# Start-up zero fills on the Pool engine in the attention phase: their order and the waits between them

A Trainium2 kernel in raw Bass, reviewed for correctness before it was run.

## The reference

~~~python
import numpy as np
import jax
import jax.numpy as jnp
def _softmax(x, axis=-1):
    return jax.nn.softmax(x, axis=axis)
def _gelu(x):
    return jax.nn.gelu(x, approximate=True)
def _silu(x):
    return jax.nn.silu(x)
def _sigmoid(x):
    return jax.nn.sigmoid(x)
def _layernorm(x, axis=-1, eps=1e-05):
    m = jnp.mean(x, axis=axis, keepdims=True)
    v = jnp.var(x, axis=axis, keepdims=True)
    return (x - m) / jnp.sqrt(v + eps)
def _scatter_add(tgt, idx, src, axis=0):
    return tgt.at[idx].add(src)
def _segment_sum(src, seg, n):
    return jax.ops.segment_sum(src, seg, n)
kernel_name = 'mk_perceiver_d1_seqx_r4_bc1ea7'
def setup_inputs(seed: int=0):
    np.random.seed(seed)
    _w = jnp.asarray
    def _rec_inputs():
        import jax
        import jax.numpy as jnp
        _rk = jax.random.key(seed)
        x = 7.22e-05 + 1 * jax.random.normal(jax.random.fold_in(_rk, 1), (32, 64, 256), jnp.float32)
        _lenS = 64 - jax.random.randint(jax.random.fold_in(_rk, 7), (32,), 0, max(1, 64 // 4) + 1, jnp.int32)
        _lenS2 = 1601 - jax.random.randint(jax.random.fold_in(_rk, 8), (32,), 0, max(1, 1601 // 4) + 1, jnp.int32)
        _ctx_768P = jax.random.normal(jax.random.fold_in(_rk, 11), (32, 16, 192), jnp.float32)
        _ctx_768c = jax.random.dirichlet(jax.random.fold_in(_rk, 511), 0.3 * jnp.ones((16,), jnp.float32), (32, 1601))
        _ctx_768t = jnp.einsum('bsk,bkd->bsd', _ctx_768c, _ctx_768P)
        _ctx_768t = _ctx_768t * jax.lax.rsqrt(jnp.mean(jnp.square(_ctx_768t)) + 1e-12) * 0.953939
        ctx_768 = -7.36909e-05 + 0.999899 * (_ctx_768t + 0.3 * jax.random.normal(jax.random.fold_in(_rk, 611), (32, 1601, 192), jnp.float32))
        return (x, ctx_768)
    x, ctx_768 = _rec_inputs()
    def _L0_xattn_setup():
        import jax, jax.numpy as jnp
        import numpy as np
        NUM_HEADS = 16
        HEAD_DIM = 64
        INNER = NUM_HEADS * HEAD_DIM
        QUERY_DIM = 256
        CONTEXT_DIM = 192
        SCALE = HEAD_DIM ** (-0.5)
        key = jax.random.key(seed)
        ks = jax.random.split(key, 6)
        B, NQ, NKV = (8, 256, 512)
        query = jax.random.normal(ks[0], (B, NQ, QUERY_DIM), dtype=jnp.float32)
        context = jax.random.normal(ks[1], (B, NKV, CONTEXT_DIM), dtype=jnp.float32)
        w_q = jax.random.normal(ks[2], (QUERY_DIM, INNER), dtype=jnp.float32) * QUERY_DIM ** (-0.5)
        w_kv = jax.random.normal(ks[3], (CONTEXT_DIM, 2 * INNER), dtype=jnp.float32) * CONTEXT_DIM ** (-0.5)
        w_out = jax.random.normal(ks[4], (INNER, QUERY_DIM), dtype=jnp.float32) * INNER ** (-0.5)
        b_out = jax.random.normal(ks[5], (QUERY_DIM,), dtype=jnp.float32) * 0.01
        return {'query': query, 'context': context, 'w_q': w_q, 'w_kv': w_kv, 'w_out': w_out, 'b_out': b_out}
    _L0_xattn_all = _L0_xattn_setup()
    _L0_xattn_in = {k: v for k, v in _L0_xattn_all.items() if k in ('w_q', 'w_kv', 'w_out', 'b_out')}
    del _L0_xattn_all
    def _L0_attn_setup():
        import jax, jax.numpy as jnp
        import numpy as np
        H = 256
        B = 8
        T = 512
        key = jax.random.key(seed)
        ks = jax.random.split(key, 12)
        s = 1.0 / np.sqrt(H)
        return {'x': jax.random.normal(ks[0], (B, T, H), dtype=jnp.float32), 'time_decay': jax.random.normal(ks[1], (H,), dtype=jnp.float32) * 0.1, 'time_first': jax.random.normal(ks[2], (H,), dtype=jnp.float32) * 0.1, 'time_mix_key': jax.random.uniform(ks[3], (1, 1, H), dtype=jnp.float32), 'time_mix_value': jax.random.uniform(ks[4], (1, 1, H), dtype=jnp.float32), 'time_mix_receptance': jax.random.uniform(ks[5], (1, 1, H), dtype=jnp.float32), 'Wk': jax.random.normal(ks[6], (H, H), dtype=jnp.float32) * s, 'Wv': jax.random.normal(ks[7], (H, H), dtype=jnp.float32) * s, 'Wr': jax.random.normal(ks[8], (H, H), dtype=jnp.float32) * s, 'Wo': jax.random.normal(ks[9], (H, H), dtype=jnp.float32) * s, 'bo': jax.random.normal(ks[10], (H,), dtype=jnp.float32) * 0.01}
    _L0_attn_all = _L0_attn_setup()
    _L0_attn_in = {k: v for k, v in _L0_attn_all.items() if k in ('time_decay', 'time_first', 'time_mix_key', 'time_mix_value', 'time_mix_receptance', 'Wk', 'Wv', 'Wr', 'Wo', 'bo')}
    del _L0_attn_all
    def _L0_ffn_setup():
        import jax, jax.numpy as jnp
        import numpy as np
        B, S, D = (4, 512, 256)
        N_EXPERTS, EXPERT_SIZE = (16, 64)
        WIDTH = N_EXPERTS * EXPERT_SIZE
        key = jax.random.key(seed)
        k_x, k_w1, k_w2, k_g = jax.random.split(key, 4)
        x = jax.random.normal(k_x, (B, S, D), dtype=jnp.float32)
        w1 = jax.random.normal(k_w1, (D, WIDTH), dtype=jnp.float32) / np.sqrt(D).astype(np.float32)
        b1 = jnp.zeros((WIDTH,), dtype=jnp.float32)
        w2 = jax.random.normal(k_w2, (WIDTH, D), dtype=jnp.float32) / np.sqrt(WIDTH).astype(np.float32)
        b2 = jnp.zeros((D,), dtype=jnp.float32)
        return {'x': x, 'w1': w1, 'b1': b1, 'w2': w2, 'b2': b2}
    _L0_ffn_all = _L0_ffn_setup()
    _L0_ffn_in = {k: v for k, v in _L0_ffn_all.items() if k in ('w1', 'b1', 'w2', 'b2')}
    del _L0_ffn_all
    return {'x': x, 'ctx_768': ctx_768, 'L0_xattn_w_q': _L0_xattn_in['w_q'], 'L0_xattn_w_kv': _L0_xattn_in['w_kv'], 'L0_xattn_w_out': _L0_xattn_in['w_out'], 'L0_xattn_b_out': _L0_xattn_in['b_out'], 'L0_attn_time_decay': _L0_attn_in['time_decay'], 'L0_attn_time_first': _L0_attn_in['time_first'], 'L0_attn_time_mix_key': _L0_attn_in['time_mix_key'], 'L0_attn_time_mix_value': _L0_attn_in['time_mix_value'], 'L0_attn_time_mix_receptance': _L0_attn_in['time_mix_receptance'], 'L0_attn_Wk': _L0_attn_in['Wk'], 'L0_attn_Wv': _L0_attn_in['Wv'], 'L0_attn_Wr': _L0_attn_in['Wr'], 'L0_attn_Wo': _L0_attn_in['Wo'], 'L0_attn_bo': _L0_attn_in['bo'], 'L0_ffn_w1': _L0_ffn_in['w1'], 'L0_ffn_b1': _L0_ffn_in['b1'], 'L0_ffn_w2': _L0_ffn_in['w2'], 'L0_ffn_b2': _L0_ffn_in['b2']}
def reference(x, ctx_768, L0_xattn_w_q, L0_xattn_w_kv, L0_xattn_w_out, L0_xattn_b_out, L0_attn_time_decay, L0_attn_time_first, L0_attn_time_mix_key, L0_attn_time_mix_value, L0_attn_time_mix_receptance, L0_attn_Wk, L0_attn_Wv, L0_attn_Wr, L0_attn_Wo, L0_attn_bo, L0_ffn_w1, L0_ffn_b1, L0_ffn_w2, L0_ffn_b2):
    import jax
    import jax.numpy as jnp
    def _L0_xattn_ref(query, context, w_q, w_kv, w_out, b_out):
        import jax, jax.numpy as jnp
        import numpy as np
        NUM_HEADS = 16
        HEAD_DIM = 64
        INNER = NUM_HEADS * HEAD_DIM
        QUERY_DIM = 256
        CONTEXT_DIM = 192
        SCALE = HEAD_DIM ** (-0.5)
        B, NQ, _ = query.shape
        NKV = context.shape[1]
        q = query @ w_q
        kv = context @ w_kv
        k, v = jnp.split(kv, 2, axis=-1)
        q = q.reshape(B, NQ, NUM_HEADS, HEAD_DIM).transpose(0, 2, 1, 3)
        k = k.reshape(B, NKV, NUM_HEADS, HEAD_DIM).transpose(0, 2, 1, 3)
        v = v.reshape(B, NKV, NUM_HEADS, HEAD_DIM).transpose(0, 2, 1, 3)
        scores = jnp.einsum('bhqd,bhkd->bhqk', q, k) * SCALE
        attn = jax.nn.softmax(scores, axis=-1)
        out = jnp.einsum('bhqk,bhkd->bhqd', attn, v)
        out = out.transpose(0, 2, 1, 3).reshape(B, NQ, INNER)
        return out @ w_out + b_out
    def _L0_attn_ref(x, time_decay, time_first, time_mix_key, time_mix_value, time_mix_receptance, Wk, Wv, Wr, Wo, bo):
        import jax, jax.numpy as jnp
        import numpy as np
        H = 256
        B = 8
        T = 512
        shifted = jnp.pad(x, ((0, 0), (1, 0), (0, 0)))[:, :-1]
        k_in = x * time_mix_key + shifted * (1.0 - time_mix_key)
        v_in = x * time_mix_value + shifted * (1.0 - time_mix_value)
        r_in = x * time_mix_receptance + shifted * (1.0 - time_mix_receptance)
        k = jnp.einsum('bth,oh->bto', k_in, Wk)
        v = jnp.einsum('bth,oh->bto', v_in, Wv)
        r = jax.nn.sigmoid(jnp.einsum('bth,oh->bto', r_in, Wr))
        td = jnp.exp(-jnp.exp(time_decay))
        def step(carry, kv):
            num, den = carry
            k_t, v_t = kv
            e = jnp.exp(time_first + k_t)
            out_t = (num + e * v_t) / (den + e)
            ek = jnp.exp(k_t)
            return ((td * num + ek * v_t, td * den + ek), out_t)
        init = (jnp.zeros((x.shape[0], x.shape[2]), x.dtype), jnp.zeros((x.shape[0], x.shape[2]), x.dtype))
        _, wkv = jax.lax.scan(step, init, (k.transpose(1, 0, 2), v.transpose(1, 0, 2)))
        wkv = wkv.transpose(1, 0, 2)
        return jnp.einsum('bth,oh->bto', r * wkv, Wo) + bo
    def _L0_ffn_ref(x, w1, b1, w2, b2):
        import jax, jax.numpy as jnp
        import numpy as np
        B, S, D = (4, 512, 256)
        N_EXPERTS, EXPERT_SIZE = (16, 64)
        WIDTH = N_EXPERTS * EXPERT_SIZE
        h = jax.nn.relu(jnp.einsum('bsd,dw->bsw', x, w1) + b1)
        return jnp.einsum('bsw,wd->bsd', h, w2) + b2
    x = x + _L0_xattn_ref(_layernorm(x, axis=-1), ctx_768, L0_xattn_w_q, L0_xattn_w_kv, L0_xattn_w_out, L0_xattn_b_out)
    x = x + _L0_attn_ref(_layernorm(x, axis=-1), L0_attn_time_decay, L0_attn_time_first, L0_attn_time_mix_key, L0_attn_time_mix_value, L0_attn_time_mix_receptance, L0_attn_Wk, L0_attn_Wv, L0_attn_Wr, L0_attn_Wo, L0_attn_bo)
    x = x + _L0_ffn_ref(_layernorm(x, axis=-1), L0_ffn_w1, L0_ffn_b1, L0_ffn_w2, L0_ffn_b2)
    return x
_drawn_inputs = setup_inputs
def setup_inputs(seed=0):
    import zlib
    import numpy as np
    out = dict(_drawn_inputs(seed))
    spreads = {'L0_ffn_b1': (0.0, 0.1), 'L0_ffn_b2': (0.0, 0.1)}
    factors = {'L0_xattn_b_out': 5.668,
     'L0_attn_time_decay': 5.774,
     'L0_attn_time_first': 7.222,
     'L0_attn_bo': 6.587}
    for name, (base, spread) in spreads.items():
        noise = np.random.default_rng([zlib.crc32(name.encode()), seed]).standard_normal(out[name].shape)
        drawn = base * np.exp(spread * noise) if base else spread * noise
        out[name] = jnp.asarray(drawn.astype(out[name].dtype))
    for name, factor in factors.items():
        out[name] = (out[name] * factor).astype(out[name].dtype)
    return out
~~~

## The kernel before

This version failed with a data race:

~~~text
RaceCondition: Serialization hazard (Pool instruction with Q7 core 6 writing SBUF partitions 96-111 then Pool instruction with Q7 core 0 writing SBUF partitions 96-111): the earlier instruction is Pool instruction #12 and engine Pool is only synchronized with Pool instructions through #9 when the current instruction issues; two Q7 cores both reading, or both writing, the same 16 SBUF partitions at the same time can corrupt data and hang the Pool engine (seen on trn2 hardware). Make the Pool engine wait for the earlier instruction's completion before it issues the current one.
Earlier instruction:
I-2106 :  PL Memset out=[dt.float32@p2_stage_set+1601:[[2048, 128], [1, 1]]] mode=Const constant=0  update:S[p2_padded]++1
Current instruction:
I-2107 :  PL Memset out=[dt.float32@p2_raw_set+239616:[[2496, 32], [1, 2496]]] mode=Const constant=0  update:S[p2_padded]++1
~~~

Parts that the change does not touch are left out, as marked.

~~~python
import numpy as np
import concourse.bass as bass
from concourse import mybir
from contextlib import ExitStack
F32 = mybir.dt.float32
F32R = mybir.dt.float32r
ALU = mybir.AluOpType
ACT = mybir.ActivationFunctionType
AX = mybir.AxisListType
P = 128
NB, NQ, DM = 32, 64, 256
NKV, DC = 1601, 192
NH, DH = 16, 64
INNER = NH * DH
HQ = NH * NQ
TOK = NB * NQ
TT = TOK // P
DCB = DC - P
SCALE = DH ** -0.5
EPS = 1e-5
def bits(ap):
    return ap.bitcast(F32)
def identity(nc, pool, ident, ident_done):
    nc.gpsimd.memset(ident[:, :], 0.0).then_inc(ident_done, 1)
    pool.wait_ge(ident_done, 1)
    nc.gpsimd.affine_select(out=ident[:, :], in_=ident[:, :], compare_op=ALU.not_equal, fill=1.0,
                            base=0, pattern=[[-1, P]], channel_multiplier=1).then_inc(ident_done, 1)
def project_queries(nc, x, w_q, wkT, qk_dram):
    KB = DM // P
    NC, CT = 4, TOK // 4
    CB = CT // NQ
    HP = NH // 2
    NSTG = 4
    PPB = HP // NSTG
    with ExitStack() as ctx:
        sb = lambda name, shape, dt=F32: ctx.enter_context(nc.sbuf_tensor("p1_" + name, shape, dt))
        pb = lambda name, shape: ctx.enter_context(nc.psum_tensor("p1_" + name, shape, F32))
        sem = lambda name: ctx.enter_context(nc.semaphore("p1_" + name))
# ... lines 39 to 63 left out
        NT = NC * KB
        AHEAD = KB
# ... lines 66 to 81 left out
        @block.gpsimd
        def _(pool):
            identity(nc, pool, ident, ident_done)
            pool.wait_ge(wq_hi_done, 1)
            nc.gpsimd.tensor_tensor(wq_lo[:, :, :], wq[:, :, :], bits(wq_hi[:, :, :]), ALU.subtract).then_inc(wq_lo_done, 1)
            pool.wait_ge(wk_hi_done, 1)
            nc.gpsimd.tensor_tensor(wks_lo[:, :, :], wks[:, :, :], bits(wks_hi[:, :, :]), ALU.subtract).then_inc(wk_lo_done, 1)
        def evacuate(eng, scalar, c, j, first):
# ... lines 90 to 190 left out
                if not first and isinstance(c, int) and c == 1 and j == 0:
                    pe.wait_ge(tp_lo, NT)
                if not first or j >= 2:
                    pe.wait_ge(stack_lo, c * HP + (j - 1))
                terms = [(wh, xh, k) for k in range(KB) for wh, xh in ((wq_hi, xT_hi), (wq_lo, xT_hi), (wq_hi, xT_lo))]
                for n, (w, xv, k) in enumerate(terms):
                    last = nc.tensor.matmul(qp[j % 2][:, :], w[:, k, j * P:(j + 1) * P], xv[:, k, bass.ds(c * CT, CT)],
                                            start=n == 0, stop=n == len(terms) - 1)
                last.then_inc(q_ready, 1)
            def qk_pair(c, j, first):
                pe.wait_ge(stack_lo, c * HP + (j + 1))
                if first and j == 0:
                    pe.wait_ge(wk_lo_done, 1)
                for r in range(2):
                    s = stack[:, j % 2, r, :]
                    if not first or j >= 1:
                        pe.wait_ge(evac_act, c * NH + (2 * (j - 1) + r + 1))
                        pe.wait_ge(evac_dve, c * NH + (2 * (j - 1) + r + 1))
                    h = 2 * j + r
                    for n, w in enumerate((wks_hi, wks_lo)):
                        nc.tensor.matmul(ap[r][:, :], w[:, h, 0:P], s, start=n == 0, stop=n == 1)
                    for n, w in enumerate((wks_hi, wks_lo)):
                        last = nc.tensor.matmul(bp[r][:, :], w[:, h, P:DC], s, start=n == 0, stop=n == 1)
                    last.then_inc(qk_ready, 1)
            def chunk(c, first, last):
                for j in range(HP):
                    if first and j + AHEAD < NT:
                        transposes(j + AHEAD)
                    if j + 1 < HP:
                        q_pair(c, j + 1, first)
                    elif not last:
                        q_pair(c + 1, 0, False)
                    qk_pair(c, j, first)
            for n in range(AHEAD):
                transposes(n)
            q_pair(0, 0, True)
            chunk(0, True, False)
            with pe.Fori(1, NC - 1) as c:
                chunk(c, False, False)
            chunk(NC - 1, False, True)
def newton_rstd(nc, dve, std, std_done):
    nc.vector.reciprocal(std[:, 2, :], std[:, 1, :]).then_inc(std_done, 1)
    dve.wait_ge(std_done, 2)
    nc.vector.tensor_tensor(std[:, 2, :], std[:, 2, :], std[:, 0, :], ALU.mult).then_inc(std_done, 1)
    dve.wait_ge(std_done, 3)
    nc.vector.tensor_tensor(std[:, 1, :], std[:, 1, :], std[:, 2, :], ALU.add).then_inc(std_done, 1)
    dve.wait_ge(std_done, 4)
    nc.vector.reciprocal(std[:, 2, :], std[:, 1, :]).then_inc(std_done, 1)
    dve.wait_ge(std_done, 5)
    nc.vector.tensor_scalar(std[:, 3, :], std[:, 2, :], 2.0, None, ALU.mult).then_inc(std_done, 1)
    dve.wait_ge(std_done, 6)
def attend(nc, ctx_in, ctxT_in, qk_dram, o_dram):
    G, R = 4, 32
    KT = -(-NKV // P)
    GK = KT * R
    PW = G * GK
    LG = (NKV - (G - 1) * GK) // R
    SB = HQ // P
    STEPS = SB * NB
    SPB = 2
    SPP = SPB * SB
    PPB = SB // 2
    LAG = 4
    OB = DC // R
    CW = NKV + NKV % 2
    CHALF = [(0, 802), (802, CW)]
    EDGE = (CW - 2 * 512) // 4 * 2
    CHUNKS = [(0, EDGE), (EDGE, EDGE + 512), (EDGE + 512, EDGE + 1024), (EDGE + 1024, CW)]
    S0 = 512 - EDGE
    MID = EDGE + 512
    THALF = [(0, 7), (7, KT)]
    MOVES = 16 * G * G
    with ExitStack() as ctx:
        sb = lambda name, shape, dt=F32: ctx.enter_context(nc.sbuf_tensor("p2_" + name, shape, dt))
        pb = lambda name, shape: ctx.enter_context(nc.psum_tensor("p2_" + name, shape, F32))
        sem = lambda name: ctx.enter_context(nc.semaphore("p2_" + name))
        raw = sb("raw", [P, KT, DC])
        stage = sb("stage", [P, 2 * HQ])
        nat = [sb(f"nat{i}", [P, KT, 2 * DC], F32R) for i in range(2)]
        ct_hi = [sb(f"ct_hi{i}", [P, 2, CW], F32R) for i in range(2)]
        ct_lo = [sb(f"ct_lo{i}", [P, CW], F32R) for i in range(2)]
        q_hi = [sb(f"q_hi{i}", [P, 2, HQ], F32R) for i in range(2)]
        q_lo = [sb(f"q_lo{i}", [P, 2, HQ], F32R) for i in range(2)]
        prob = sb("prob", [P, PW])
        turned = sb("turned", [P, 4, PW])
        landed = sb("landed", [P, 4, G, KT, R])
        pt_hi, pt_lo = sb("pt_hi", [P, KT, G, R], F32R), sb("pt_lo", [P, KT, G, R], F32R)
        part, o_q = sb("part", [P, DC]), sb("o_q", [P, DC])
        o_t = sb("o_t", [P, OB, SB, R])
        halfmax, negmax = sb("halfmax", [P, 2, 2]), sb("negmax", [P, 2])
        rowsum, rowtot, rinv = sb("rowsum", [P, 2, 2]), sb("rowtot", [P, 2]), sb("rinv", [P, SB])
        scores = pb("scores", [P, 2048])
        acc = [pb(f"acc{i}", [P, 512]) for i in range(2)]
        raw_in, ct_a_in, ct_b_in, qk_in = sem("raw_in"), sem("ct_a_in"), sem("ct_b_in"), sem("qk_in")
        padded = sem("padded")
        ct_a_hi_done, ct_a_done = sem("ct_a_hi_done"), sem("ct_a_done")
        ct_b_hi_done, ct_b_done = sem("ct_b_hi_done"), sem("ct_b_done")
        q_hi_done, q_done = sem("q_hi_done"), sem("q_done")
        nat_hi_done, nat_done = sem("nat_hi_done"), sem("nat_done")
        left_ready, scores_ready = sem("left_ready"), sem("scores_ready")
        halfmax_done, max_done = sem("halfmax_done"), sem("max_done")
        exp_left, exp_done = sem("exp_left"), sem("exp_done")
        rowtot_done, rinv_done = sem("rowtot_done"), sem("rinv_done")
        turned_done = sem("turned_done")
        moved = [sem("moved0"), sem("moved1")]
        pt_hi_done, pt_lo_done = sem("pt_hi_done"), sem("pt_lo_done")
        acc_ready, part_done, acc_read, o_done = sem("acc_ready"), sem("part_done"), sem("acc_read"), sem("o_done")
        stored = [sem("stored0"), sem("stored1")]
        block = ctx.enter_context(nc.Block())
        first_a = turned[:, 0, 0:CW]
        first_q = turned[:, 1:3, :].rearrange("p s n -> p (s n)")[:, 0:2 * HQ].rearrange("p (k n) -> p k n", n=HQ)
        first_b = turned[:, 3, 0:CW]
        stage_q = stage[:, :].rearrange("p (k n) -> p k n", n=HQ)
        by_step = lambda t: t.rearrange("p (i s x) -> p s i x", s=SB, x=R)
        stepped = lambda t: t.rearrange("p (s i x) -> p s i x", i=G, x=R)
        by_tile = lambda slot, t0, t1: landed[:, slot, :, t0:t1, :].rearrange("p i t x -> p t i x")
        def passes(eng, body):
            body(0, True, False)
            with eng.Fori(1, NB // SPB - 1) as r:
                body(r, False, False)
            body(NB // SPB - 1, False, True)
        @block.sync
        def _(sp):
            def load_raw(n):
                src = ctx_in[bass.ds(n, 1), :, :].rearrange("a k c -> (a k) c")
                for g in range(G):
                    tiles = KT if g < G - 1 else LG
                    rows = src[g * GK:g * GK + tiles * R, :].rearrange("(t x) c -> x t c", x=R)
                    sp.dma_start(raw[g * R:(g + 1) * R, 0:tiles, :], rows).then_inc(raw_in, 16)
                tail = (G - 1) * GK + LG * R
                sp.dma_start(raw[(G - 1) * R:(G - 1) * R + NKV - tail, LG, :], src[tail:NKV, :]).then_inc(raw_in, 16)
            def load_ct_a(n, dst=stage):
                src = ctxT_in[bass.ds(n, 1), :, :].rearrange("a c k -> (a c) k")
                sp.dma_start(dst[:, 0:NKV], src[0:P, :]).then_inc(ct_a_in, 16)
            def load_ct_b(n, dst=stage):
                src = ctxT_in[bass.ds(n, 1), :, :].rearrange("a c k -> (a c) k")
                sp.dma_start(dst[0:DCB, 0:NKV], src[P:DC, :]).then_inc(ct_b_in, 16)
                sp.dma_start(dst[DCB:P, 0:NKV], src[P:DC, :]).then_inc(ct_b_in, 16)
            def load_qk(n, dst=stage_q):
                src = qk_dram[bass.ds(n, 1), :, :].rearrange("a c n -> (a c) n")
                sp.dma_start(dst[:, 0, :], src[0:P, :]).then_inc(qk_in, 16)
                sp.dma_start(dst[0:DCB, 1, :], src[P:DC, :]).then_inc(qk_in, 16)
                sp.dma_start(dst[DCB:P, 1, :], src[P:DC, :]).then_inc(qk_in, 16)
            def move(m, par, fresh):
                sp.wait_ge(turned_done, m * 2 + 2)
                if not fresh:
                    sp.wait_ge(pt_lo_done, m * 4 - 4)
                slots = slice(2 * par, 2 * par + 2)
                for i in range(G):
                    for g in range(G):
                        dst = landed[g * R:(g + 1) * R, slots, i, :, :].rearrange("p s t x -> p s (t x)")
                        sp.dma_start(dst, turned[i * R:(i + 1) * R, slots, g * GK:(g + 1) * GK]).then_inc(moved[par], 16)
            def store(b, half):
                sp.wait_ge(o_done, b * SB + (half + 1) * (SB // 2))
                w = SB // 2
                dst = o_dram[bass.ds(b, 1), :, :].rearrange("a (k x) (i n) -> i x (a k) n", x=R, i=G)
                for i in range(G):
                    src = o_t[i * R:(i + 1) * R, :, half * w:(half + 1) * w, :].rearrange("p k s x -> p k (s x)")
                    sp.dma_start(dst[i, :, :, half * w * R:(half + 1) * w * R], src).then_inc(stored[half], 16)
            def body(r, first, last):
                for u in range(SPB):
                    n = r * SPB + u
                    begins, ends = first and u == 0, last and u == SPB - 1
                    if not begins and not ends:
                        sp.wait_ge(ct_b_done, n * 2 + 2)
                        load_ct_a(n + 1)
                    if not begins:
                        move(n * PPB - 1, 1, False)
                        store(n - 1, 0)
                    if not ends:
                        sp.wait_ge(ct_a_done, n * 2 + 4)
                        load_qk(n + 1)
                    move(n * PPB, 0, begins)
                    if not ends:
                        sp.wait_ge(nat_done, n * 2 + 2)
                        load_raw(n + 1)
                    move(n * PPB + 1, 1, begins)
                    if not begins:
                        store(n - 1, 1)
                    if not ends:
                        sp.wait_ge(q_done, n * 2 + 4)
                        load_ct_b(n + 1)
                    move(n * PPB + 2, 0, False)
            sp.wait_ge(padded, 5)
            load_ct_a(0, first_a)
            load_qk(0, first_q)
            load_ct_b(0, first_b)
            load_raw(0)
            load_ct_a(1)
            passes(sp, body)
            move(NB * PPB - 1, 1, False)
            store(NB - 1, 0)
            store(NB - 1, 1)
            for s in stored:
                sp.wait_ge(s, 16 * G * NB)
        @block.gpsimd
        def _(pool):
            nc.gpsimd.memset(first_a[:, NKV:CW], 0.0).then_inc(padded, 1)
            nc.gpsimd.memset(first_b[:, NKV:CW], 0.0).then_inc(padded, 1)
            nc.gpsimd.memset(stage[:, NKV:CW], 0.0).then_inc(padded, 1)
            nc.gpsimd.memset(raw[(G - 1) * R:P, :, :], 0.0).then_inc(padded, 1)
            nc.gpsimd.memset(prob[:, NKV:PW], 0.0).then_inc(padded, 1)
            def low(p, slot):
                for h, (t0, t1) in enumerate(THALF):
                    pool.wait_ge(pt_hi_done, p * 2 + (h + 1))
                    nc.gpsimd.tensor_tensor(pt_lo[:, t0:t1, :, :], by_tile(slot, t0, t1), bits(pt_hi[:, t0:t1, :, :]),
                                            ALU.subtract).then_inc(pt_lo_done, 1)
            def prepare(n, u, par, ends):
                if u in (0, 1) and not ends:
                    lo, hi = CHALF[u]
                    pool.wait_ge(ct_a_hi_done, n * 2 + (3 + u))
                    nc.gpsimd.tensor_tensor(ct_lo[1 - par][:, lo:hi], stage[:, lo:hi], bits(ct_hi[1 - par][:, 0, lo:hi]),
                                            ALU.subtract).then_inc(ct_a_done, 1)
                if u in (3, 4) and not ends:
                    pool.wait_ge(q_hi_done, n * 2 + u)
                    nc.gpsimd.tensor_tensor(stepped(q_lo[1 - par][:, u - 3, :]), by_step(stage_q[:, u - 3, :]),
                                            bits(stepped(q_hi[1 - par][:, u - 3, :])), ALU.subtract).then_inc(q_done, 1)
                if u in (6, 7) and not ends:
                    lo, hi = CHALF[u - 6]
                    pool.wait_ge(ct_b_hi_done, n * 2 + (u - 3))
                    dst = ct_hi[1 - par][DCB:P, 1, lo:hi]
                    nc.gpsimd.tensor_tensor(dst, stage[DCB:P, lo:hi], bits(dst), ALU.subtract).then_inc(ct_b_done, 1)
            def prepare_nat(n, h, par):
                t0, t1 = THALF[h]
                x = nat[par]
                pool.wait_ge(nat_hi_done, n * 2 + (h + 1))
                nc.gpsimd.tensor_tensor(x[:, t0:t1, DC:2 * DC], raw[:, t0:t1, :], bits(x[:, t0:t1, 0:DC]),
                                        ALU.subtract).then_inc(nat_done, 1)
            def body(r, first, last):
                for j in range(SPP):
                    u, n, par = j % SB, r * SPB + j // SB, j // SB
                    begins, ends = first and j < SB, last and j >= SB
                    if not (first and j < LAG):
                        low(r * SPP + (j - LAG), j % 4)
                    prepare(n, u, par, ends)
                    if u == 2 and not begins:
                        prepare_nat(n, 1, par)
                    if u == 5 and not ends:
                        prepare_nat(n + 1, 0, 1 - par)
            passes(pool, body)
            for j in range(LAG):
                low(STEPS + j - LAG, j % 4)
        @block.scalar
        def _(act):
            def half_out(p, ring, par, fresh):
                act.wait_ge(acc_ready, p + 1)
                act.wait_ge(rinv_done, p + 1)
                if not fresh:
                    act.wait_ge(acc_read, p)
                nc.scalar.activation(part[:, :], acc[par][:, DC:2 * DC], ACT.Copy, scale=rinv[:, ring:ring + 1]).then_inc(part_done, 1)
            def high(p, count, slot, fresh):
                act.wait_ge(moved[slot // 2], count)
                if not fresh:
                    act.wait_ge(acc_ready, p)
                for t0, t1 in THALF:
                    nc.scalar.activation(pt_hi[:, t0:t1, :, :], by_tile(slot, t0, t1), ACT.Copy).then_inc(pt_hi_done, 1)
            def prepare(n, u, par, ends):
                if u in (0, 1) and not ends:
                    lo, hi = CHALF[u]
                    act.wait_ge(ct_a_in, n * 16 + 32)
                    nc.scalar.activation(ct_hi[1 - par][:, 0, lo:hi], stage[:, lo:hi], ACT.Copy).then_inc(ct_a_hi_done, 1)
                if u in (3, 4) and not ends:
                    act.wait_ge(qk_in, n * 48 + 96)
                    nc.scalar.activation(stepped(q_hi[1 - par][:, u - 3, :]), by_step(stage_q[:, u - 3, :]), ACT.Copy).then_inc(q_hi_done, 1)
                if u in (6, 7) and not ends:
                    lo, hi = CHALF[u - 6]
                    act.wait_ge(ct_b_in, n * 32 + 64)
                    nc.scalar.activation(ct_hi[1 - par][:, 1, lo:hi], stage[:, lo:hi], ACT.Copy).then_inc(ct_b_hi_done, 1)
            def prepare_nat(n, h, par, fresh):
                t0, t1 = THALF[h]
                act.wait_ge(raw_in, n * 80 + 80)
                if not fresh:
                    act.wait_ge(acc_ready, n * SB - SB)
                nc.scalar.activation(nat[par][:, t0:t1, 0:DC], raw[:, t0:t1, :], ACT.Copy).then_inc(nat_hi_done, 1)
            def step(r, j, first):
                s, par = r * SPP + j, j % 2
                act.wait_ge(max_done, s + 1)
                if not (first and j == 0):
                    act.wait_ge(turned_done, s)
                for h, (lo, hi, done) in enumerate(((0, MID, exp_left), (MID, NKV, exp_done))):
                    nc.scalar.activation(prob[:, lo:hi], scores[:, S0 + lo:S0 + hi], ACT.Exp, bias=negmax[:, par:par + 1],
                                         accum_out=rowsum[:, par, h:h + 1]).then_inc(done, 1)
            def drain(r, j, first):
                if not (first and j < LAG + 1):
                    half_out(r * SPP + (j - LAG - 1), (j - LAG - 1) % SB, (j - LAG - 1) % 2, first and j == LAG + 1)
            def raise_high(r, j, first):
                if not (first and j < LAG):
                    p = r * SPP + (j - LAG)
                    high(p, (r * (SPP // 4) + j // 4) * MOVES, j % 4, first and j == LAG)
            def body(r, first, last):
                for j in range(SPP):
                    u, n, par = j % SB, r * SPB + j // SB, j // SB
                    begins, ends = first and j < SB, last and j >= SB
                    drain(r, j, first)
                    raise_high(r, j, first)
                    step(r, j, first)
                    prepare(n, u, par, ends)
                    if u == 2 and not begins:
                        prepare_nat(n, 1, par, first and j < 2 * SB)
                    if u == 5 and not ends:
                        prepare_nat(n + 1, 0, 1 - par, begins)
            act.wait_ge(ct_a_in, 16)
            nc.scalar.activation(ct_hi[0][:, 0, :], first_a, ACT.Copy).then_inc(ct_a_hi_done, 2)
            act.wait_ge(qk_in, 48)
            for k in range(2):
                nc.scalar.activation(stepped(q_hi[0][:, k, :]), by_step(first_q[:, k, :]), ACT.Copy).then_inc(q_hi_done, 1)
            act.wait_ge(ct_b_in, 32)
            nc.scalar.activation(ct_hi[0][:, 1, :], first_b, ACT.Copy).then_inc(ct_b_hi_done, 2)
            act.wait_ge(raw_in, 80)
            nc.scalar.activation(nat[0][:, :, 0:DC], raw[:, :, :], ACT.Copy).then_inc(nat_hi_done, 2)
            act.wait_ge(padded, 5)
            passes(act, body)
            for j in range(LAG + 1):
                drain(NB // SPB, j, False)
                if j < LAG:
                    raise_high(NB // SPB, j, False)
        @block.vector
        def _(dve):
            def out(p, ring, par, fresh_half):
                dve.wait_ge(part_done, p + 1)
                nc.vector.scalar_tensor_tensor(o_q[:, :], acc[par][:, 0:DC], rinv[:, ring:ring + 1], part[:, :], ALU.mult,
                                               ALU.add).then_inc(acc_read, 1)
                dve.wait_ge(acc_read, p + 1)
                if fresh_half is not None:
                    dve.wait_ge(stored[ring // (SB // 2)], fresh_half)
                nc.vector.transpose(o_t[:, :, ring, :], o_q[:, :].rearrange("p (k x) -> p k x", x=R)).then_inc(o_done, 1)
            def drain(r, j, first):
                if first and j < LAG + 1:
                    return
                k = j - LAG - 1
                ring, batch = k % SB, k // SB
                fresh = ring % (SB // 2) != 0 or (first and batch == 0)
                out(r * SPP + k, ring, k % 2, None if fresh else (r * SPB + batch) * (16 * G))
            def step(r, j, first):
                s, par = r * SPP + j, j % 2
                dve.wait_ge(left_ready, s + 1)
                nc.vector.tensor_reduce(halfmax[:, par, 0:1], scores[:, S0:S0 + MID], AX.X, ALU.max, negate=True).then_inc(halfmax_done, 1)
                dve.wait_ge(scores_ready, s + 1)
                nc.vector.tensor_reduce(halfmax[:, par, 1:2], scores[:, S0 + MID:S0 + NKV], AX.X, ALU.max,
                                        negate=True).then_inc(halfmax_done, 1)
                dve.wait_ge(halfmax_done, s * 2 + 2)
                nc.vector.tensor_tensor(negmax[:, par:par + 1], halfmax[:, par, 0:1], halfmax[:, par, 1:2], ALU.min).then_inc(max_done, 1)
                drain(r, j, first)
                dve.wait_ge(exp_done, s + 1)
                if not (first and j < 4):
                    dve.wait_ge(moved[j // 2 % 2], (r * (SPP // 4) + j // 4) * MOVES)
                nc.vector.transpose(turned[:, j % 4, :], prob[:, :]).then_inc(turned_done, 1)
                nc.vector.tensor_tensor(rowtot[:, par:par + 1], rowsum[:, par, 0:1], rowsum[:, par, 1:2], ALU.add).then_inc(rowtot_done, 1)
                dve.wait_ge(rowtot_done, s + 1)
                nc.vector.reciprocal(rinv[:, j % SB:j % SB + 1], rowtot[:, par:par + 1]).then_inc(rinv_done, 1)
            def body(r, first, last):
                for j in range(SPP):
                    step(r, j, first)
            lower = slice(DCB, P)
            dve.wait_ge(ct_a_hi_done, 2)
            nc.vector.tensor_tensor(ct_lo[0][:, :], first_a, bits(ct_hi[0][:, 0, :]), ALU.subtract).then_inc(ct_a_done, 2)
            for k in range(2):
                dve.wait_ge(q_hi_done, k + 1)
                nc.vector.tensor_tensor(stepped(q_lo[0][:, k, :]), by_step(first_q[:, k, :]), bits(stepped(q_hi[0][:, k, :])),
                                        ALU.subtract).then_inc(q_done, 1)
            dve.wait_ge(ct_b_hi_done, 2)
            nc.vector.tensor_tensor(ct_hi[0][lower, 1, :], first_b[lower], bits(ct_hi[0][lower, 1, :]), ALU.subtract).then_inc(ct_b_done, 2)
            dve.wait_ge(nat_hi_done, 2)
            nc.vector.tensor_tensor(nat[0][:, :, DC:2 * DC], raw[:, :, :], bits(nat[0][:, :, 0:DC]), ALU.subtract).then_inc(nat_done, 2)
            passes(dve, body)
            for j in range(LAG + 1):
                drain(NB // SPB, j, False)
        @block.tensor
        def _(pe):
            def step_scores(r, j, first):
                s, b, par = r * SPP + j, r * SPB + j // SB, j // SB
                if j % SB == 0:
                    pe.wait_ge(ct_a_done, b * 2 + 2)
                    pe.wait_ge(q_done, b * 2 + 2)
                    pe.wait_ge(ct_b_done, b * 2 + 2)
                q = lambda t, k: t[par][:, k, (j % SB) * P:(j % SB + 1) * P]
                for c, (lo, hi) in enumerate(CHUNKS):
                    if c % 2 == 0 and not (first and j == 0):
                        pe.wait_ge(exp_left if c == 0 else exp_done, s)
                    ct_a, ct_b, ct_al = (t[:, lo:hi] for t in (ct_hi[par][:, 0, :], ct_hi[par][:, 1, :], ct_lo[par]))
                    terms = ((q(q_hi, 0), ct_a), (q(q_lo, 0), ct_a), (q(q_hi, 0), ct_al), (q(q_hi, 1), ct_b), (q(q_lo, 1), ct_b))
                    for m, (w, x) in enumerate(terms):
                        last = nc.tensor.matmul(scores[:, S0 + lo:S0 + hi], w, x, start=m == 0, stop=m == len(terms) - 1)
                    if c == 1:
                        last.then_inc(left_ready, 1)
                last.then_inc(scores_ready, 1)
            def product(r, j, first):
                k = j - LAG
                p, b, x = r * SPP + k, r * SPB + k // SB, nat[k // SB % 2]
                if not (first and k < 2):
                    pe.wait_ge(acc_read, p - 1)
                for h, (t0, t1) in enumerate(THALF):
                    if k % SB == 0:
                        pe.wait_ge(nat_done, b * 2 + (h + 1))
                    pe.wait_ge(pt_lo_done, p * 2 + (h + 1))
                    for t in range(t0, t1):
                        nc.tensor.matmul(acc[k % 2][:, 0:2 * DC], pt_hi[:, t, :, :].rearrange("p i x -> p (i x)"), x[:, t, :], start=t == 0, stop=False,
                                         skip_group_check=True)
                        last = nc.tensor.matmul(acc[k % 2][:, 0:DC], pt_lo[:, t, :, :].rearrange("p i x -> p (i x)"), x[:, t, 0:DC], start=False,
                                                stop=t == KT - 1, skip_group_check=True)
                last.then_inc(acc_ready, 1)
            def body(r, first, last):
# ... lines 593 to 599 left out
def attention_output(nc, w_kv, w_out, b_out, x, o_dram, resid):
    NC, CT = 4, TOK // 4
    CB, CTT = CT // NQ, CT // P
    HP = NH // 2
    DEEP = 4
    W = 2 * NQ
    with ExitStack() as ctx:
        sb = lambda name, shape, dt=F32: ctx.enter_context(nc.sbuf_tensor("p3_" + name, shape, dt))
        pb = lambda name, shape: ctx.enter_context(nc.psum_tensor("p3_" + name, shape, F32))
        sem = lambda name: ctx.enter_context(nc.semaphore("p3_" + name))
# ... lines 610 to 661 left out
        @block.gpsimd
        def _(pool):
            nc.gpsimd.memset(bits(wv_hi[:, :, :, :, :]), 0.0).then_inc(zeroed, 1)
            def split(c, j):
                i = j % DEEP
                pool.wait_ge(oa_hi_done, c * HP + (j + 1))
                nc.gpsimd.tensor_tensor(oa_lo[i][:, :, :], oa[i][:, :, :], bits(oa_hi[i][:, :, :]),
                                        ALU.subtract).then_inc(oa_lo_done, 1)
            def chunk(c, first, last):
                for j in range(HP):
                    split_next(c, j, last, split)
                    if first:
                        if j == 0:
                            pool.wait_ge(x_in, 16)
                            pool.wait_ge(b_in, 16)
                        for t in range(j * TT // HP, (j + 1) * TT // HP):
                            nc.gpsimd.tensor_tensor(resid[:, t, :], resid[:, t, :], bias[:, :], ALU.add).then_inc(biased, 1)
            for j in range(DEEP):
                split(0, j)
            over_chunks(pool, chunk)
        def wv_place(dst, blk, r):
            half = slice(r * DH, (r + 1) * DH)
# ... lines 684 to 783 left out
def mix_and_feed(nc, channels, squares, bo, w1, b1_cols, w2, b2, resid, out):
    NC, CT = 4, TOK // 4
    CB, CTT = CT // NQ, CT // P
    KB = DM // P
    WIDTH = w1.shape[1]
    FB = WIDTH // P
    NM = 3 * KB
    BR = 33
    with ExitStack() as ctx:
        sb = lambda name, shape, dt=F32: ctx.enter_context(nc.sbuf_tensor("p4_" + name, shape, dt))
        pb = lambda name, shape: ctx.enter_context(nc.psum_tensor("p4_" + name, shape, F32))
        sem = lambda name: ctx.enter_context(nc.semaphore("p4_" + name))
# ... lines 796 to 846 left out
        LN = CTT + 7 + 1 + 5
        WS = 9
# ... lines 849 to 877 left out
        @block.gpsimd
        def _(pool):
            identity(nc, pool, ident, ident_done)
            nc.gpsimd.memset(bias_raw[:, :, :], 0.0).then_inc(bias_zero, 1)
            nc.gpsimd.memset(xnT[:, :, :, 0:1], 0.0).then_inc(zeroed, 1)
# ... lines 883 to 885 left out
            nc.gpsimd.memset(tdm[:, :, :, :], 1.0).then_inc(zeroed, 1)
            pool.wait_ge(zeroed, 2 * KB + 2)
            nc.gpsimd.memset(tdm[:, :, :, 0:1], 0.0).then_inc(zeroed, 1)
            nc.gpsimd.memset(bits(ones[:, :]), 1.0).then_inc(ones_done, 1)
            def mixed_sub(c):
                for n in range(NM):
                    k, m = n // 3, n % 3
                    pool.wait_ge(mix_hi, c * NM + (n + 1))
                    nc.gpsimd.tensor_tensor(mixed_lo[:, m, k, :], mixed[:, m, :, :].rearrange("p b q -> p (b q)"),
                                            bits(mixed_hi[:, m, k, :]), ALU.subtract).then_inc(mix_lo, 1)
            def wkv_sub(c):
                for o in range(KB):
                    pool.wait_ge(wkv_hi_done, c * KB + (o + 1))
                    nc.gpsimd.tensor_tensor(wkv_lo[:, o, :], wkv[o][:, :], bits(wkv_hi[:, o, :]), ALU.subtract).then_inc(wkv_lo_done, 1)
            def feed_sub(c):
                for k in range(KB):
                    pool.wait_ge(tp_read[1], c * KB + (k + 1))
                    nc.gpsimd.tensor_tensor(zT_lo[:, k, :], zT[:, k, :], bits(zT_hi[:, k, :]), ALU.subtract).then_inc(zT_lo_done, 1)
            def hidden_sub(c):
                for f in range(FB):
                    pool.wait_ge(hid_done, c * FB + (f + 1))
                    if not fresh(c) and f == 0:
                        pool.wait_ge(y_ready, c * CTT)
                    nc.gpsimd.tensor_tensor(hid_lo[:, f, :], hid[f % 2][:, :], bits(hid_hi[:, f, :]), ALU.subtract).then_inc(hid_lo_done, 1)
            def run(i, stages):
# ... lines 911 to 918 left out
                if isinstance(i, int) and i == -2:
                    pool.wait_ge(w2_hi_done, 1)
                    nc.gpsimd.tensor_tensor(w2_lo[:, :, :], w2_raw, bits(w2_hi[:, :, :]), ALU.subtract).then_inc(w2_lo_done, 1)
            passes(pool, run)
        @block.scalar
        def _(act):
# ... lines 925 to 1227 left out
def kernel(x, ctx_768, L0_xattn_w_q, L0_xattn_w_kv, L0_xattn_w_out, L0_xattn_b_out, L0_attn_time_decay,
# ... lines 1229 to 1243 left out
    t = {name: nc.dram_tensor(f"in_{name}", a.shape, F32, kind="ExternalInput").ap() for name, a in data.items()}
    out = nc.dram_tensor("out_x", (NB, NQ, DM), F32, kind="ExternalOutput").ap()
    qk_dram = nc.dram_tensor("qk_scratch", (NB, DC, HQ), F32).ap()
    o_dram = nc.dram_tensor("o_scratch", (NB, DC, HQ), F32).ap()
# ... lines 1248 to 1250 left out
def perceiver_layer(nc, t, qk_dram, o_dram, out):
    project_queries(nc, t["x"], t["w_q"], t["wkT"], qk_dram)
    attend(nc, t["ctx"], t["ctxT"], qk_dram, o_dram)
    with nc.sbuf_tensor("resid", [P, TT, DM], F32) as resid:
# ... lines 1255 to 1257 left out
~~~

## The change

The attention phase zero-fills the padding of its staging, probability and raw-context buffers on the Pool engine before any load starts. Four of those fills cover all 128 partitions, and the raw fill covers only partitions 96-127, which other Q7 cores serve. The change runs the four full-width fills first, waits for them on `padded`, runs the raw fill alone, and waits for it before Pool goes on. The rest of the phase keeps its order, and the loads still start at `padded` 5.

~~~diff
--- before.py
+++ after.py
@@ -387,10 +387,12 @@
         def _(pool):
             nc.gpsimd.memset(first_a[:, NKV:CW], 0.0).then_inc(padded, 1)
             nc.gpsimd.memset(first_b[:, NKV:CW], 0.0).then_inc(padded, 1)
             nc.gpsimd.memset(stage[:, NKV:CW], 0.0).then_inc(padded, 1)
+            nc.gpsimd.memset(prob[:, NKV:PW], 0.0).then_inc(padded, 1)
+            pool.wait_ge(padded, 4)
             nc.gpsimd.memset(raw[(G - 1) * R:P, :, :], 0.0).then_inc(padded, 1)
-            nc.gpsimd.memset(prob[:, NKV:PW], 0.0).then_inc(padded, 1)
+            pool.wait_ge(padded, 5)
             def low(p, slot):
                 for h, (t0, t1) in enumerate(THALF):
                     pool.wait_ge(pt_hi_done, p * 2 + (h + 1))
                     nc.gpsimd.tensor_tensor(pt_lo[:, t0:t1, :, :], by_tile(slot, t0, t1), bits(pt_hi[:, t0:t1, :, :]),
~~~

## The check

The check is the build for the chip, then a run in the instruction-level simulator with its race detector on. The run must end, and the outputs must be finite and agree with the reference within bounds. The ways it can end:

A. it passes
B. a data race: two accesses to the same memory (SBUF, PSUM or DRAM) that nothing orders, a PSUM bank conflict among them
C. a semaphore race: a wait that different increments can meet, or an increment or clear that is not ordered with a wait and can change what the wait sees
D. deadlock or hang: instructions wait on each other for ever, whether the build finds the cycle, the simulator stops, or the run times out
E. NaN or inf turns up in an output or on the way
F. wrong values: finite, but they differ from the reference by more than the check allows
G. a read of memory that was never written or still holds another tile's data, or an access out of bounds
H. the build refuses the kernel: no space, an operand or instruction that the hardware rules do not allow, or a check of the builder such as low-precision accumulation
I. the chip stops the program with an error

## The review, before the run

**The edited block.** Four full-width memsets raise `padded` to 4, then `pool.wait_ge(padded, 4)`. The raw memset raises it to 5, then `pool.wait_ge(padded, 5)`. The total is still five, so `sp.wait_ge(padded, 5)` and `act.wait_ge(padded, 5)` are met. Before the first wait only four increments exist and all are needed, so no other set can meet it. The reported pair (core 6 on 96-111, then core 0 on 96-111) is now ordered, and so is whatever Pool runs next. No cycle arises, since Pool waits only on its own finished work.

**Other Pool instructions that start above partition 0.** The reported message shows that a 32-partition Pool instruction at partition 96 is served by cores 0 and 1. The Trainium skill's "GPSIMD Engine Reference" says consecutive Pool instructions are no barrier between cores. Its reach table lets cores 0-3 cover 64-127.

`prepare` has such an instruction for u = 6 and 7: `dst = ct_hi[1 - par][DCB:P, 1, lo:hi]`, with DCB = 64. By the same mapping core 0 takes 64-79, core 1 80-95, core 2 96-111 and core 3 112-127. In `low`, which covers 128 partitions, cores 4-7 take those ranges. The two kinds alternate on Pool.

First trip, n = 0:
- j = 6: `low(2, 2)` issues two full-width subtracts after `pt_hi_done` 5 and 6. The half-width subtract then waits only for `ct_b_hi_done` 3, from ACT. That wait covers `low(2)` only if PE runs `product` before `step_scores`, and the PE body is not shown.
- j = 7: `low(3, 3)` follows the half-width subtract and waits for `pt_hi_done` 7. ACT raises it after `moved[1]` reaches 256 and `acc_ready` reaches 3. `acc_ready` 3 comes from `product(2)`, which needs `pt_lo_done` 6, raised by `low(2)` before the half-width subtract.
- The half-width subtract raises `ct_b_done` to 3. Its readers are `pe.wait_ge(ct_b_done, b * 2 + 2)` at b = 1 and `sp.wait_ge(ct_b_done, n * 2 + 2)` at n = 1. Both wait for 4, and neither gates `pt_hi_done` 7.

So nothing orders the half-width subtract (core 0 on 64-79) before `low(3)` (core 4 on 64-79), whichever way PE is arranged. Both instructions read and write SBUF there. This is the hazard class already reported, and the same pattern recurs in every batch that prepares a successor.

**Checked and found safe.**
- `prob` padding: ACT waits for `padded` 5 before its loop, and DVE's full transpose follows `exp_done`.
- `first_a` and `first_b` padding: written before SP loads and read by ACT after the load waits.
- `stage` column 1601 is overwritten by `load_qk`. It stays finite and feeds only score column 1601, which neither the max nor the exp reads.
- `raw` tail: rows 96-127 are zeroed before `load_raw`. Later loads rewrite the same subset, so the zeros persist.
- `moved` counts: 16 DMAs of 16 per move equals `MOVES` = 256.
- SBUF: about 205 KiB per partition, unchanged by the edit.
- Start-up `lower` subtract: on DVE, so no Q7 mapping applies.
- Numerics are untouched: the same fills, only reordered.

**Least trust.** The `u in (6, 7)` branch of Pool's `prepare`, next to `low`. The remaining doubt is whether the detector maps a 64-partition access at partition 64 to cores 0-3 as it mapped the 32-partition access at 96. Some left-out lines of the later phases also run on Pool.

Chances: A 13%, B 80%, C 1%, D 1%, E 1%, F 2%, G 1%, H 1%, I 0%.

Forecast: B.

## The result

The version failed with a semaphore race.

~~~text
SemaphoreRace: SP (I-1289) increments semaphore 125:p2_ct_a_in from 16 to 32 and is not ordered after Activation (I-2548)'s wait for it >= 16, which can be met by SP (I-1278) (incremented it to 16) and also by this update: on hardware the wait may pass after either.
~~~

## The repair

A later version passed the same check. Against the failing version:

~~~diff
--- before.py
+++ after.py
@@ -370,18 +370,19 @@
                     if not ends:
                         sp.wait_ge(q_done, n * 2 + 4)
                         load_ct_b(n + 1)
                     move(n * PPB + 2, 0, False)
             sp.wait_ge(padded, 5)
             load_ct_a(0, first_a)
             load_qk(0, first_q)
             load_ct_b(0, first_b)
             load_raw(0)
+            sp.wait_ge(ct_a_hi_done, 2)
             load_ct_a(1)
             passes(sp, body)
             move(NB * PPB - 1, 1, False)
             store(NB - 1, 0)
             store(NB - 1, 1)
             for s in stored:
                 sp.wait_ge(s, 16 * G * NB)
         @block.gpsimd
         def _(pool):
@@ -404,20 +405,22 @@
                     nc.gpsimd.tensor_tensor(ct_lo[1 - par][:, lo:hi], stage[:, lo:hi], bits(ct_hi[1 - par][:, 0, lo:hi]),
                                             ALU.subtract).then_inc(ct_a_done, 1)
                 if u in (3, 4) and not ends:
                     pool.wait_ge(q_hi_done, n * 2 + u)
                     nc.gpsimd.tensor_tensor(stepped(q_lo[1 - par][:, u - 3, :]), by_step(stage_q[:, u - 3, :]),
                                             bits(stepped(q_hi[1 - par][:, u - 3, :])), ALU.subtract).then_inc(q_done, 1)
                 if u in (6, 7) and not ends:
                     lo, hi = CHALF[u - 6]
                     pool.wait_ge(ct_b_hi_done, n * 2 + (u - 3))
+                    pool.wait_ge(pt_lo_done, (n * SB + u - LAG) * 2 + 2)
                     dst = ct_hi[1 - par][DCB:P, 1, lo:hi]
                     nc.gpsimd.tensor_tensor(dst, stage[DCB:P, lo:hi], bits(dst), ALU.subtract).then_inc(ct_b_done, 1)
+                    pool.wait_ge(ct_b_done, n * 2 + (u - 3))
             def prepare_nat(n, h, par):
                 t0, t1 = THALF[h]
                 x = nat[par]
                 pool.wait_ge(nat_hi_done, n * 2 + (h + 1))
                 nc.gpsimd.tensor_tensor(x[:, t0:t1, DC:2 * DC], raw[:, t0:t1, :], bits(x[:, t0:t1, 0:DC]),
                                         ALU.subtract).then_inc(nat_done, 1)
             def body(r, first, last):
                 for j in range(SPP):
                     u, n, par = j % SB, r * SPB + j // SB, j // SB
@@ -502,33 +505,35 @@
             nc.scalar.activation(nat[0][:, :, 0:DC], raw[:, :, :], ACT.Copy).then_inc(nat_hi_done, 2)
             act.wait_ge(padded, 5)
             passes(act, body)
             for j in range(LAG + 1):
                 drain(NB // SPB, j, False)
                 if j < LAG:
                     raise_high(NB // SPB, j, False)
         @block.vector
         def _(dve):
-            def out(p, ring, par, fresh_half):
+            def out(p, ring, par, fresh_half, first):
                 dve.wait_ge(part_done, p + 1)
+                if not first:
+                    dve.wait_ge(o_done, p)
                 nc.vector.scalar_tensor_tensor(o_q[:, :], acc[par][:, 0:DC], rinv[:, ring:ring + 1], part[:, :], ALU.mult,
                                                ALU.add).then_inc(acc_read, 1)
                 dve.wait_ge(acc_read, p + 1)
                 if fresh_half is not None:
                     dve.wait_ge(stored[ring // (SB // 2)], fresh_half)
                 nc.vector.transpose(o_t[:, :, ring, :], o_q[:, :].rearrange("p (k x) -> p k x", x=R)).then_inc(o_done, 1)
             def drain(r, j, first):
                 if first and j < LAG + 1:
                     return
                 k = j - LAG - 1
                 ring, batch = k % SB, k // SB
                 fresh = ring % (SB // 2) != 0 or (first and batch == 0)
-                out(r * SPP + k, ring, k % 2, None if fresh else (r * SPB + batch) * (16 * G))
+                out(r * SPP + k, ring, k % 2, None if fresh else (r * SPB + batch) * (16 * G), first and k == 0)
             def step(r, j, first):
                 s, par = r * SPP + j, j % 2
                 dve.wait_ge(left_ready, s + 1)
                 nc.vector.tensor_reduce(halfmax[:, par, 0:1], scores[:, S0:S0 + MID], AX.X, ALU.max, negate=True).then_inc(halfmax_done, 1)
                 dve.wait_ge(scores_ready, s + 1)
                 nc.vector.tensor_reduce(halfmax[:, par, 1:2], scores[:, S0 + MID:S0 + NKV], AX.X, ALU.max,
                                         negate=True).then_inc(halfmax_done, 1)
                 dve.wait_ge(halfmax_done, s * 2 + 2)
                 nc.vector.tensor_tensor(negmax[:, par:par + 1], halfmax[:, par, 0:1], halfmax[:, par, 1:2], ALU.min).then_inc(max_done, 1)
~~~

## Which parts matter

Each of these was run through the same check:

- only the part of the repair at lines 379 to 379 (from `load_ct_a(1)`) of the failing version: failed with a data race ("RaceCondition: Serialization hazard (Pool instruction with Q7 core 4 reading SBUF partitions 64-79 then Pool instruction with Q7 core 0 reading SBUF partitions 64-79): the earlier instruction is Pool instruction #25 and engine Pool is only synchronized with Pool instructions through #22 when the current instruction issues; two Q7 cores both reading, or both writing, the same 16 SBUF partitions at the same time can corrupt data and hang the Pool engine (seen on trn2 hardware). Make the Pool engine wait for the earlier instruction's completion before it is")
- only the part of the repair at lines 413 to 415 (from `dst = ct_hi[1 - par][DCB:P, 1, lo:hi]`) of the failing version: failed with a semaphore race, as before
- the repair without its part at lines 379 to 379 (from `load_ct_a(1)`) of the failing version: failed with a semaphore race, as before
- the repair without its part at lines 413 to 415 (from `dst = ct_hi[1 - par][DCB:P, 1, lo:hi]`) of the failing version: failed with a data race ("RaceCondition: Serialization hazard (Pool instruction with Q7 core 4 reading SBUF partitions 64-79 then Pool instruction with Q7 core 0 reading SBUF partitions 64-79): the earlier instruction is Pool instruction #25 and engine Pool is only synchronized with Pool instructions through #22 when the current instruction issues; two Q7 cores both reading, or both writing, the same 16 SBUF partitions at the same time can corrupt data and hang the Pool engine (seen on trn2 hardware). Make the Pool engine wait for the earlier instruction's completion before it is")

## Why

**The fault.** Two loads in flight share the semaphore `ct_a_in`, and ACT waits for a count that either can supply. SP's start-up runs:

- `load_ct_a(0, first_a)`
- `load_qk(0, first_q)`
- `load_ct_b(0, first_b)`
- `load_raw(0)`
- `load_ct_a(1)`

After `sp.wait_ge(padded, 5)` there is no wait between these calls. Both `load_ct_a` calls end in `.then_inc(ct_a_in, 16)`. ACT opens with `act.wait_ge(ct_a_in, 16)` and then converts `first_a`.

The message fits by count. The first call issues one DMA, I-1278. Then come three for `load_qk`, two for `load_ct_b` and five for `load_raw`. The eleventh DMA after I-1278 is I-1289, the single DMA of `load_ct_a(1)`. It raises the count "from 16 to 32". Nothing orders that increment after ACT's wait for 16, so the wait "may pass after either".

In the loop the same semaphore is guarded. For n = 1 SP waits `ct_b_done` 4 before `load_ct_a(2)`. Pool reaches 4 only after ACT's u = 7 copy, and ACT issues that after its own wait for `ct_a_in` 32 at u = 0.

The reported change did not create the fault. It edits only Pool lines, and `load_ct_a(1)` stood there before. The earlier version stopped on the Pool memsets first.

**What removes it.** `sp.wait_ge(ct_a_hi_done, 2)` before `load_ct_a(1)`. ACT's conversion of `first_a` raises `ct_a_hi_done` by 2, and ACT issues it after its wait for 16. The next increments of `ct_a_hi_done` need `ct_a_in` 32, which needs the second load. So only that first conversion can meet the new wait, and load 1 cannot start until ACT's wait has passed. ACT's first conversion needs nothing later from SP, so there is no cycle. This is a cure, because 16 then means load 0 alone. The runs agree: the repair without this line fails as before, and the part at 413 to 415 alone leaves the semaphore race.

**A second fault behind it.** With only the SP line repaired, the check fails with a Pool serialization hazard, core 4 then core 0 reading partitions 64-79. The first message numbers the `stage` memset #12. If waits take no number, `prob` is #13 and `raw` #14. The first trip then gives:

- u = 0, 1 and 3: #15 to #17
- `low(0)` and u = 4: #18 to #20
- `low(1)`: #21 and #22
- `prepare_nat`: #23
- `low(2)`: #24 and #25

The next instruction is the u = 6 subtract into `ct_hi[1 - par][DCB:P, 1, lo:hi]`. "Through #22" fits too: ACT's `acc_ready` wait at p = 2 implies that `low(1)` ended. The added `pt_lo_done` wait is (0 + 6 - 4) * 2 + 2 = 6 there, the end of `low(2)`. The added `ct_b_done` wait is 3, the subtract's own increment; it holds back the next Pool instruction. The run without this part shows that the part is needed for a pass, but it has nothing to do with `ct_a_in`.

**Not settled.** The Vector part (`dve.wait_ge(o_done, p)` before `o_q` is rewritten) has no run of its own and no run that leaves out that part alone. It plays no part in the reported race. Whether the check needs it was not run, nor was each of the two Pool waits alone.

## On a chip

It could do harm on a chip: engines that finish early on `load_ct_a(1)` can fill the count to 16 before `first_a` has fully landed, and ACT would then convert stale data without any error. This rests on the Trainium skill's "DMA: Bandwidth & Descriptors", which reports stale partitions on trn2 in one test program when two DMAs in flight shared a semaphore; this kernel was not run on a chip.

## The review in hindsight

The review missed the fault that came first and gave C 1%. What it lacks is a check of who raises `ct_a_in`. Its nearest line is "`first_a` and `first_b` padding: written before SP loads and read by ACT after the load waits." That holds for the padding, since every load follows `padded` 5, but the review did not go on to ask whether `act.wait_ge(ct_a_in, 16)` means that load 0 has landed. `load_ct_a(1)`, printed four calls after `load_ct_a(0, first_a)` with no wait in between, adds another 16 to the same semaphore. The review counted `padded` and `moved` but never `ct_a_in`.

Its main finding was a real but later fault. The run with only the SP line repaired fails with a data race between a full-width Pool instruction and one on partitions 64-127, the place the review trusted least.

The pair reported there is core 4 then core 0. Counted from #12, that is `low(2)` before the u = 6 subtract, the order the review left open for lack of the PE body. The order it held certain, the subtract before `low(3)`, was not the one reported.

## What to carry to other kernels

List every DMA that raises a semaphore and, for each wait, ask whether a later DMA could already be in flight and supply part of the count. Start-up prefetches deserve this most: here the loop's loads were gated by consumer semaphores while the hand-written prologue issued load 1 with no wait after load 0. Where a later DMA could, a cure is to gate the next load on the consumer of the earlier one, or to give each in-flight slot its own semaphore, as the skill's rule asks. When a change cures one reported race, check again from the start of the phase, since here each report named one fault while another stood behind it.
